# A change to a kernel

A Trainium2 kernel in raw Bass. Each change is traced through the code before it is run; then its result is given, and at the end why.

## The inputs

The reference program's inputs, by name, type and shape:

~~~text
x: float32 [4, 2048, 512]
ctx_1024: float32 [4, 154, 512]
g_xattn: float32 [1]
g_ffn: float32 [1]
L0_xattn_Wq: float32 [512, 512]
L0_xattn_Wk: float32 [512, 512]
L0_xattn_Wv: float32 [512, 512]
L0_xattn_Wo: float32 [512, 512]
L0_ffn_W_r: float32 [512, 512]
L0_ffn_W_k: float32 [512, 512]
L0_ffn_W_v: float32 [512, 512]
L0_ffn_mu_r: float32 [512]
L0_ffn_mu_k: float32 [512]
~~~

## The kernel

This version passes the check below. Parts that the changes do not touch are left out, as marked.

~~~python
from contextlib import ExitStack
import concourse.bass as bass
from concourse import mybir
F32 = mybir.dt.float32
F32R = mybir.dt.float32r
F16 = mybir.dt.float16
ALU = mybir.AluOpType
ACT = mybir.ActivationFunctionType
AX = mybir.AxisListType
HI, LO = 0, 1
PRODUCTS = ((HI, HI), (HI, LO), (LO, HI))
def flamingo_block(nc, x, ctx_columns, g_xattn, g_ffn, Wq, Wk, Wv, Wo, W_r, W_k, W_v, mu_r, mu_k, out):
    B, T, D = x.shape
    H = 16
    DH = D // H
    P = 128
    C = D // P
    G = H // 4
    N = 512
    TT = N // P
    BLOCKS = B * T // N
    PER_BATCH = T // N
    S = 154
    TAIL = 32
    OVER = P + TAIL - S
    SCALE = float(DH) ** -0.5
    EPS = 1e-5
# ... lines 28 to 30 left out
    k_scratch = nc.dram_tensor("k_scratch", [B, P, 2, G, P], F32, kind="Internal").ap()
    kt_scratch = nc.dram_tensor("kt_scratch", [P, 2, G, B * TAIL], F32, kind="Internal").ap()
    v_scratch = nc.dram_tensor("v_scratch", [B, P, 2, D], F16, kind="Internal").ap()
    vt_scratch = nc.dram_tensor("vt_scratch", [B, TAIL, 2, D], F16, kind="Internal").ap()
    with ExitStack() as ctx:
        def sb(name, shape, dt):
            return ctx.enter_context(nc.sbuf_tensor(name, shape, dt))
        def psum(name):
            return ctx.enter_context(nc.psum_tensor(name, [P, 512], F32))
        def sem(name):
            return ctx.enter_context(nc.semaphore(name))
        def as_loaded(name):
            with nc.sbuf_tensor(f"{name}_loaded", [P, 2, C, N], F32) as whole:
                return whole[:, LO, :, :]
        def parts(name):
            return as_loaded(name), sb(name, [P, 2, C, N], F32R)
# ... lines 47 to 51 left out
        with nc.sbuf_tensor("x2_before", [P, C * N], F32), nc.sbuf_tensor("x2", [P, C, N + 1], F32) as x2:
            pass
        buf2 = sb("buf2", [P, 2, C, N], F32R)
        sb("x2_end", [P, 2 * C], F32)
        buf3_loaded, buf3 = parts("buf3")
# ... lines 57 to 99 left out
        o_bank, d_bank = psum("o_bank"), psum("d_bank")
        g_bank = [psum(f"g_bank{n}") for n in range(2)]
# ... lines 102 to 133 left out
        mT_done, mT_ready = sem("mT_done"), sem("mT_ready")
# ... lines 135 to 144 left out
        xn2_last, x2_half = sem("xn2_last"), sem("x2_half")
        diff_last = [sem("diff_last01"), sem("diff_last23")]
        xk_mixed, xk_hi = sem("xk_mixed"), sem("xk_hi")
        xr_mixed, xr_hi = sem("xr_mixed"), sem("xr_hi")
        xk_lo, xr_lo = sem("xk_lo"), sem("xr_lo")
        k_done, k2_ready, k2_hi, k2_lo = (sem(n) for n in ("k_done", "k2_ready", "k2_hi", "k2_lo"))
        relu_ready = [sem("relu01_ready"), sem("relu23_ready")]
        out_last = sem("out_last")
        r_done, th_ready, v_done, u_ready, out_ready = (sem(n) for n in ("r_done", "th_ready", "v_done", "u_ready", "out_ready"))
        SCORE_UNITS = G * 5
        score_bank = [s_bank[n % 4] for _ in range(G) for n in range(5)]
        ROUNDS = [[(g, t) for t in range(3)] for g in range(3)] + [[(g, 3) for g in range(3)], [(3, t) for t in range(3)], [(3, 3)]]
        MAX_UNITS = 4 * len(ROUNDS)
        LAST = BLOCKS - 1
        xT_bank = [d_bank, s_bank[1], s_bank[2], s_bank[3]]
        x2_bank = [(o_bank, d_bank)[t % 2] for t in range(TT)]
        mT_bank = o_bank
        xk_bank = [(o_bank, d_bank)[c % 2] for c in range(C)]
        xr_bank = [d_bank, d_bank, o_bank, d_bank]
        K_BANK = R_BANK = V_BANK = WO_BANK = [g_bank[n] for n in (0, 1, 0, 1)]
        HALF = N // 2
        K_END = s_bank[0:2] + s_bank[3:4] + g_bank[0:1]
        R_END = [g_bank[1], d_bank, g_bank[1], d_bank]
        V_END = [s_bank[2], o_bank, s_bank[0], s_bank[1]]
        V3_END = s_bank[2]
        MIX_END = [s_bank[2], o_bank]
        X2_END = [o_bank, d_bank, d_bank, d_bank]
        Q_BANK = [g_bank[n] for n in (1, 0, 1, 0)]
        K_LOADS, V_LOADS = 7, 5
        early = ((Wk, buf1, buf1_loaded), (Wq, WqT, WqT_loaded), (Wv, buf2, buf2_loaded))
        late = ((Wo, WoT, WoT_loaded), (W_k, WkT2, WkT2_loaded), (W_v, WvT2, WvT2_loaded), (W_r, WrT, WrT_loaded))
        weights = early + late
        gate_of = {len(early): gate[:, 2:3], len(early) + 2: gate[:, 3:4]}
        EARLY_UNITS, ALL_UNITS = C * len(early), C * len(weights)
        def units(n):
            return range(C * n, C * n + C)
        ctx_loaded_at, ctx_parts = (buf3_loaded, xnT_loaded), (buf3, xnT)
        TILES, FIRST_TILE = (2, 3), (0, 2)
        KV = [(0, "k", g) for g in range(G)] + [(0, "v", m) for m in range(2)] + [
            (1, "k", 0), (1, "k", 1), (1, "v", 0), (1, "k", 2), (1, "v", 1), (1, "k", 3), (1, "v", 2)]
        KV_UNITS, FIRST_LATER = len(KV), G + 2
        LATER_STORES = [16 * (B - 1) if kind == "k" else 16 for _, kind, _ in KV[G + 2:]]
# ... lines 187 to 189 left out
        def v_stage(m):
            return place[:, (4, 7, 6)[m], :].bitcast(F16).rearrange("p (s n) -> p s n", s=2)
        def kv_place(u, part):
            item, kind, n = KV[u]
            if kind == "v":
                return v_stage(n)[:, part, :]
            return first_keys[:, part, n, :] if item == 0 else k_stage[:, n % 2, part, :]
        def kv_product(u):
            return kv_bank[u][:, 0:P * TILES[KV[u][0]]] if KV[u][1] == "k" else kv_bank[u][:, :]
        def w_part(u, part):
            return weights[u // C][1][:, part, u % C, :]
        def w_loaded(u):
            return weights[u // C][2][:, u % C, :]
        block = ctx.enter_context(nc.Block())
        def half(h):
            return slice(HALF * h, HALF * h + HALF)
        def halves(h):
            return LAST * C + C * h
        def wait_relu(eng, i, c):
            eng.wait_ge(relu_ready[c // 2], 2 * i + c % 2 + 1)
        def later(eng, semaphore, value):
            if not isinstance(value, int) or value > 0:
                eng.wait_ge(semaphore, value)
        @block.sync
        def _(sp):
            def load_weight(u, signal):
                sp.dma_start(w_loaded(u), weights[u // C][0][P * (u % C):P * (u % C) + P, :]).then_inc(signal, 16)
            def load_ctx(item):
                first, last = P * FIRST_TILE[item], P * (FIRST_TILE[item] + TILES[item])
                sp.dma_start(ctx_loaded_at[item][:, :, 0:last - first],
                             ctx_columns[:, first:last].rearrange("(c p) n -> p c n", p=P)).then_inc(ctx_loaded[item], 16)
            def load_first_keys():
                sp.wait_ge(kv_hi, G)
                sp.wait_ge(kv_lo, G)
                sp.wait_ge(consts_ready, 1)
                made = first_keys.bitcast(F32)
                sp.dma_start(k_all[:, :, 0:P].bitcast(F32), made[:, HI, :, P:2 * P]).then_inc(k_loaded, 16)
                sp.dma_start(k_all[:, :, P:S].bitcast(F32), made[:, HI, :, OVER:TAIL]).then_inc(k_loaded, 16)
                sp.dma_start(k_low[:, :, :].bitcast(F32), made[:, LO, :, P:2 * P]).then_inc(k_loaded, 16)
                for j in range(4):
                    rows = slice(DH * j, DH * j + DH)
                    sp.dma_start(k_tail[rows, :, :, j, :].bitcast(F32), made[rows, :, :, 0:TAIL]).then_inc(k_loaded, 16)
            def store_first_keys():
                sp.dma_start(kt_scratch, first_keys[:, :, :, 0:P].bitcast(F32)).then_inc(k_stored, 16)
                sp.dma_start(k_scratch[0], first_keys[:, :, :, P:2 * P].bitcast(F32)).then_inc(k_stored, 16)
            def load_first_values():
                sp.wait_ge(kv_hi, G + 2)
                sp.wait_ge(kv_lo, G + 2)
                for j in range(4):
                    rows = slice(DH * j, DH * j + DH)
                    sp.dma_start(v_tail[rows, :, :, j, :], v_stage(0)[0:TAIL, :, :].rearrange("r s (g j d) -> r s g j d", g=G, j=4)[:, :, :, j, :]).then_inc(v_loaded, 16)
                sp.dma_start(v_main[:, :, :], v_stage(1)).then_inc(v_loaded, 16)
            def store_first_values():
                sp.dma_start(vt_scratch.rearrange("b r s n -> (b r) s n"), v_stage(0)).then_inc(v_stored, 16)
                sp.dma_start(v_scratch[0], v_stage(1)).then_inc(v_stored, 16)
            def store_later(n):
                u = FIRST_LATER + n
                _, kind, m = KV[u]
                sp.wait_ge(kv_hi, u + 1)
                sp.wait_ge(kv_lo, u + 1)
                if kind == "k":
                    for b in range(1, B):
                        sp.dma_start(k_scratch[b, :, :, m, :], k_stage[:, m % 2, :, P * (b - 1):P * b].bitcast(F32)).then_inc(later_stored[n], 16)
                else:
                    sp.dma_start(v_scratch[m + 1], v_stage(m)).then_inc(later_stored[n], 16)
            def load_xa(i, t):
                sp.dma_start(xa[:, t, :], x_tiles[i, t]).then_inc(xa_loaded[t], 16)
            def load_x1(i, t):
                sp.dma_start(x1[:, t, :], x_tiles[i, t]).then_inc(x1_loaded[t], 16)
            def load_keys(i):
                later(sp, scores_done, i * SCORE_UNITS)
                b = i // PER_BATCH
                sp.dma_start(k_all[:, :, 0:P].bitcast(F32), k_scratch[b, :, HI, :, :]).then_inc(k_loaded, 16)
                sp.dma_start(k_all[:, :, P:S].bitcast(F32), kt_scratch[:, HI, :, bass.ds(b * TAIL + OVER, S - P)]).then_inc(k_loaded, 16)
                sp.dma_start(k_low[:, :, :].bitcast(F32), k_scratch[b, :, LO, :, :]).then_inc(k_loaded, 16)
                for j in range(4):
                    rows = slice(DH * j, DH * j + DH)
                    sp.dma_start(k_tail[rows, :, :, j, :].bitcast(F32), kt_scratch[rows, :, :, bass.ds(b * TAIL, TAIL)]).then_inc(k_loaded, 16)
            def load_values(i):
                later(sp, av_done, i * G)
                b = i // PER_BATCH
                for j in range(4):
                    rows = slice(DH * j, DH * j + DH)
                    sp.dma_start(v_tail[rows, :, :, j, :], vt_scratch[b].rearrange("r s (g j d) -> r s g j d", g=G, j=4)[:, :, :, j, :]).then_inc(v_loaded, 16)
                sp.dma_start(v_main[:, :, :], v_scratch[b]).then_inc(v_loaded, 16)
            def store_out(i, t):
                sp.wait_ge(out_ready, i * TT + t + 1)
                sp.dma_start(out_tiles[i, t], x1[:, t, :] if t < TT - 1 else kept).then_inc(out_stored[t], 16)
            def keep_x1(i):
                later(sp, out_stored[TT - 1], 16 * i)
                sp.wait_ge(xn2_last, i + 1)
                sp.dma_start(kept, x1[:, TT - 1, :]).then_inc(x1_kept, 16)
# ... lines 282 to 290 left out
            for n, m in enumerate((mu_r, mu_k)):
                sp.dma_start(mu[:, n, :], m.rearrange("(c p) -> p c", p=P), allow_slow_non_contiguous=True).then_inc(small_loaded, 16)
            for u in units(2):
                load_weight(u, early_loaded[u])
# ... lines 295 to 353 left out
        def _(pool):
            done = [0]
            def link(ins):
                done[0] += 1
                ins.then_inc(chain["pool"], 1)
                pool.wait_ge(chain["pool"], done[0])
# ... lines 360 to 387 left out
            def norm(which, i, t):
                n = i * TT + t + 1
                last = which == 1 and t == TT - 1
                pool.wait_ge(mean_ready[which], 2 * n)
                nc.gpsimd.tensor_tensor(ve[:, which, t:t + 1], mv[:, which, t, 1:2], eps[:, :], ALU.add).then_inc(var_eps_ready[which], 1)
                pool.wait_ge(var_eps_ready[which], n)
                nc.gpsimd.tensor_tensor(rstd[:, which, t:t + 1], ve[:, which, t:t + 1], minus_half[:, :], ALU.pow).then_inc(rstd_ready[which], 1)
                if last:
                    return
                pool.wait_ge(rstd_ready[which], n)
                nc.gpsimd.tensor_tensor(nb[:, which, t:t + 1], nm[:, which, t:t + 1], rstd[:, which, t:t + 1], ALU.mult).then_inc(norm_ready[which], 1)
            def first_column(i):
                later(pool, r_done, i * TT)
                later(pool, carry_ready, i)
                nc.gpsimd.tensor_tensor(x2[:, :, 0], carry[:, :], flag[:, bass.ds(i, 1)].to_broadcast([P, C]), ALU.mult).then_inc(x2_first, 1)
            def difference(i, t):
                pool.wait_ge(x2_ready, i * TT + t + 1)
                if t == 0:
                    pool.wait_ge(x2_first, i + 1)
                    pool.wait_ge(attn_hi, (i + 1) * G)
                tokens, before = slice(1 + P * t, 1 + P * t + P), slice(P * t, P * t + P)
                nc.gpsimd.tensor_tensor(diff[:, :, before], x2[:, :, tokens], x2[:, :, before], ALU.subtract).then_inc(diff_ready, 1)
            def q_low(i, g):
                pool.wait_ge(q_copied, i * G + g + 1)
                nc.gpsimd.tensor_tensor(buf4[:, LO, g, :], q32[g], buf4[:, HI, g, :].bitcast(F32), ALU.subtract).then_inc(q_lo, 1)
            def k2_square(i, c):
                wait_relu(pool, i, c)
                nc.gpsimd.tensor_tensor(k2[c % 2], k2[c % 2], k2[c % 2], ALU.mult).then_inc(k2_ready, 1)
            def k2_low(i, c):
                pool.wait_ge(k2_hi, i * C + c + 1)
                nc.gpsimd.tensor_tensor(buf1[:, LO, c, :], k2[c % 2], buf1[:, HI, c, :].bitcast(F32), ALU.subtract).then_inc(k2_lo, 1)
            def attn_low(i, g):
                pool.wait_ge(attn_hi, i * G + g + 1)
                nc.gpsimd.tensor_tensor(buf3[:, LO, g, :], attn32, buf3[:, HI, g, :].bitcast(F32), ALU.subtract).then_inc(attn_lo, 1)
            def output(i, t):
                if t == TT - 1:
                    pool.wait_ge(x1_kept, 16 * (i + 1))
                pool.wait_ge(u_ready, i * TT + t + 2)
                rows = x1[:, t, :] if t < TT - 1 else kept
                nc.gpsimd.tensor_tensor(rows, th[t % 2], rows, ALU.add).then_inc(out_ready, 1)
            def k2_parts(i):
                for c in range(C):
                    k2_square(i, c)
                    k2_low(i, c)
            def ctx_low_later():
                for m in range(TILES[1]):
                    parts, tokens = ctx_parts[1], slice(P * m, P * m + P)
                    pool.wait_ge(ctx_hi, FIRST_TILE[1] + m + 1)
                    nc.gpsimd.tensor_tensor(parts[:, LO, :, tokens], ctx_loaded_at[1][:, :, tokens], parts[:, HI, :, tokens].bitcast(F32),
                                            ALU.subtract).then_inc(ctx_lo_pool, 1)
            def weight_low(some):
                for u in some:
                    pool.wait_ge(w_hi, u + 1)
                    nc.gpsimd.tensor_tensor(w_part(u, LO), w_loaded(u), w_part(u, HI).bitcast(F32), ALU.subtract).then_inc(w_lo_pool, 1)
# ... lines 442 to 453 left out
            def step(i, ffn, pre):
# ... lines 455 to 483 left out
                difference(i, 2)
                pool.wait_ge(xk_mixed, (i + 1) * C)
                q_low(i + 1, 3)
                if ffn:
# ... lines 488 to 500 left out
            for h in range(2):
                for c in range(C):
                    n = halves(h) + c + 1
                    pool.wait_ge(relu_ready[0], 2 * LAST + C * h + c + 1)
                    nc.gpsimd.tensor_tensor(k2_end[c], k2_end[c], k2_end[c], ALU.mult).then_inc(k2_ready, 1)
                    pool.wait_ge(k2_hi, n)
# ... lines 507 to 512 left out
        def _(act):
            def high(dst, src, done):
                nc.scalar.activation(dst, src, ACT.Copy).then_inc(done, 1)
            def weight_high(u):
                if u < EARLY_UNITS:
                    act.wait_ge(early_loaded[u], 16)
                else:
                    act.wait_ge(late_loaded[u // C - 3], 16 * C)
                src = w_loaded(u)
                if u // C in gate_of:
                    act.wait_ge(dve_small, 3)
                    nc.scalar.activation(w_part(u, HI), src, ACT.Copy, scale=gate_of[u // C]).then_inc(w_hi, 1)
                else:
                    high(w_part(u, HI), src, w_hi)
            def ctx_high(item):
                act.wait_ge(ctx_loaded[item], 16)
                for m in range(TILES[item]):
                    tokens = slice(P * m, P * m + P)
                    high(ctx_parts[item][:, HI, :, tokens], ctx_loaded_at[item][:, :, tokens], ctx_hi)
# ... lines 532 to 547 left out
            def norm1(i, t):
                act.wait_ge(norm_ready[0], i * TT + t + 1)
                nc.scalar.activation(xa[:, t, :], xa[:, t, :], ACT.Identity, bias=nb[:, 0, t:t + 1],
                                     scale=rstd[:, 0, t:t + 1]).then_inc(xn1_ready, 1)
# ... lines 552 to 555 left out
            def norm2(i, t, pre):
                if t >= 2:
                    act.wait_ge(x2_done, i * TT + t - 1)
                elif pre:
                    act.wait_ge(xT_done, (i + 1) * TT + t + 1)
                act.wait_ge(norm_ready[1], i * (TT - 1) + t + 1)
                nc.scalar.activation(xn2[t % 2], x1[:, t, :], ACT.Identity, bias=nb[:, 1, t:t + 1],
                                     scale=rstd[:, 1, t:t + 1]).then_inc(xn2_ready, 1)
            def xT_high(i, t):
                act.wait_ge(xT_done, i * TT + t + 1)
                later(act, q_done, i * G)
                high(xnT[:, HI, :, P * t:P * t + P], xT_bank[t][:, :].rearrange("p (c n) -> p c n", c=C), xT_hi)
            def q_high(i, g, loop):
                act.wait_ge(q_done, i * G + g + 1)
                if loop:
                    act.wait_ge(scores_done, i * SCORE_UNITS)
                high(buf4[:, HI, g, :], Q_BANK[g][:, :], q_hi)
            def q_copy(i, g, loop):
                if g < 2:
                    act.wait_ge(xT_done, i * TT + g + 3)
                else:
                    act.wait_ge(q_lo, i * G + g - 1)
                nc.scalar.activation(q32[g], Q_BANK[g][:, :], ACT.Copy).then_inc(q_copied, 1)
            def q_split(i, g, loop):
                q_high(i, g, loop)
                q_copy(i, g, loop)
            def k2_high(i, c):
                act.wait_ge(k2_ready, i * C + c + 1)
                high(buf1[:, HI, c, :], k2[c % 2], k2_hi)
            def k_relu(i, c):
                act.wait_ge(k_done, i * C + c + 1)
                later(act, k2_lo, i * C)
                nc.scalar.activation(k2[c], K_BANK[c][:, :], ACT.Relu).then_inc(relu_ready[0], 1)
            def exps(i, g, n):
                m = 5 * g + n
                bank = score_bank[m]
                act.wait_ge(scores_done, i * SCORE_UNITS + m + 1)
                later(act, av_done, i * G + g)
                nc.scalar.activation(pq[:, n, HI, :], bank[:, :], ACT.Exp, scale=SCALE).then_inc(p_hi, 1)
                nc.scalar.activation(bank[:, :], bank[:, :], ACT.Exp, scale=SCALE).then_inc(p_full, 1)
            def tanh_r(i, t, bank=R_BANK):
                act.wait_ge(r_done, i * TT + t + 1)
                if t >= 2:
                    act.wait_ge(out_ready, i * TT + t - 1)
                else:
                    act.wait_ge(k2_lo, i * C + 1)
                    act.wait_ge(xr_mixed, i * C + 1)
                nc.scalar.activation(th[t % 2], bank[t][:, :], ACT.Tanh, scale=0.5).then_inc(th_ready, 1)
            def attn_high(i, g):
                act.wait_ge(attn32_ready, i * G + g + 1)
                high(buf3[:, HI, g, :], attn32, attn_hi)
            def x2_copy(i, t):
                act.wait_ge(x2_done, i * TT + t + 1)
                later(act, r_done, i * TT)
                dst, src = x2[:, :, 1 + P * t:1 + P * t + P], x2_bank[t][:, :].rearrange("p (c n) -> p c n", c=C)
                if t < TT - 1:
                    nc.scalar.activation(dst, src, ACT.Copy).then_inc(x2_ready, 1)
                else:
                    nc.scalar.activation(dst[:, 0:2, :], src[:, 0:2, :], ACT.Copy).then_inc(x2_half, 1)
                    nc.scalar.activation(dst[:, 2:4, :], src[:, 2:4, :], ACT.Copy).then_inc(x2_ready, 1)
            def mix_high(i, dst, c, src, mixed_ready, hi_ready):
                act.wait_ge(mixed_ready, i * C + c + 1)
                high(dst[:, HI, c, :], src[c][:, :], hi_ready)
            def xr_high(i, c):
                mix_high(i, buf2, c, xr_bank, xr_mixed, xr_hi)
            def xk_high(i, c):
                mix_high(i, buf3, c, xk_bank, xk_mixed, xk_hi)
            def mT_copy(i):
                act.wait_ge(mT_done, i + 1)
                high(mT[:, :], mT_bank[:, :], mT_ready)
            for t in range(TT):
                xT_high(0, t)
            act.wait_ge(small_loaded, 64)
            nc.scalar.activation(gate_tanh[:, 0:2], gate[:, 0:2], ACT.Tanh).then_inc(gates_ready, 1)
            for u in units(2):
                weight_high(u)
            late_highs = [u for n in (3, 4, 5, 6) for u in units(n)]
            for u in late_highs[:2]:
                weight_high(u)
            for g in range(G):
                q_split(0, g, False)
                for u in late_highs[3 * g + 2:3 * g + 5]:
                    weight_high(u)
            ctx_high(1)
            kv_high(G)
            for u in late_highs[3 * G + 2:]:
                weight_high(u)
            kv_high(G + 1)
            def step(i, ffn, pre):
                if ffn:
                    k_relu(i - 1, 0)
                    k_relu(i - 1, 1)
                    xr_high(i - 1, 0)
                mT_copy(i)
                if ffn:
                    k2_high(i - 1, 0)
                    xr_high(i - 1, 1)
                    xr_high(i - 1, 2)
                exps(i, 0, 0)
                exps(i, 0, 1)
                if ffn:
                    xr_high(i - 1, 3)
                    k2_high(i - 1, 1)
                exps(i, 0, 2)
                exps(i, 0, 3)
                if not ffn:
                    kv_high(FIRST_LATER)
                exps(i, 0, 4)
                if ffn:
                    k2_high(i - 1, 2)
                    tanh_r(i - 1, 0)
                    k2_high(i - 1, 3)
                else:
                    kv_high(FIRST_LATER + 1)
                for g in range(1, G):
                    exps(i, g, 0)
                    exps(i, g, 1)
                    attn_high(i, g - 1)
                    if not ffn and g == 3:
                        kv_high(KV_UNITS - 1)
# ... lines 676 to 711 left out
            step(BLOCKS - 1, True, False)
            def end_high(dst, h, c, mixed_ready, hi_ready):
                act.wait_ge(mixed_ready, halves(h) + c + 1)
                high(dst[:, HI, c, half(h)], MIX_END[c % 2][:, half(h)], hi_ready)
            def end_k_high(h, c):
                end_high(xk_end, h, c, xk_mixed, xk_hi)
            def end_r_high(h, c):
                end_high(xr_end, h, c, xr_mixed, xr_hi)
            def end_relu(h, c):
                act.wait_ge(k_done, halves(h) + c + 1)
                if h:
                    act.wait_ge(k2_lo, halves(0) + c + 1)
                nc.scalar.activation(k2_end[c], K_END[c][:, half(h)], ACT.Relu).then_inc(relu_ready[0], 1)
            def end_k2_high(h, c):
                act.wait_ge(k2_ready, halves(h) + c + 1)
                high(buf1[:, HI, c, half(h)], k2_end[c], k2_hi)
            def end_tanh(t):
                act.wait_ge(r_done, LAST * TT + t + 1)
                nc.scalar.activation(th_end[t], R_END[t][:, :], ACT.Tanh, scale=0.5).then_inc(th_ready, 1)
            def end_x2_copy(t):
                act.wait_ge(x2_done, LAST * TT + t + 1)
                later(act, r_done, LAST * TT)
                nc.scalar.activation(x2[:, :, 1 + P * t:1 + P * t + P],
                                     X2_END[t][:, :].rearrange("p (c n) -> p c n", c=C), ACT.Copy).then_inc(x2_ready, 1)
# ... lines 736 to 764 left out
        def _(dve):
            def low(dst, src, hi, done):
                nc.vector.tensor_tensor(dst, src, hi.bitcast(F32), ALU.subtract).then_inc(done, 1)
            dve.wait_ge(heads_ready, 1)
            nc.vector.tensor_copy(negsel[:, :, :].rearrange("p g n -> p (g n)"), place[:, 6, :]).then_inc(dve_small, 1)
            def weight_low(units):
                for u in units:
                    dve.wait_ge(w_hi, u + 1)
                    if u // C in gate_of:
                        nc.vector.scalar_tensor_tensor(w_part(u, LO), w_loaded(u), gate_of[u // C], w_part(u, HI).bitcast(F32),
                                                       ALU.mult, ALU.subtract).then_inc(w_lo, 1)
                    else:
                        low(w_part(u, LO), w_loaded(u), w_part(u, HI), w_lo)
            def ctx_low():
                for m in range(TILES[0]):
                    parts, tokens = ctx_parts[0], slice(P * m, P * m + P)
                    dve.wait_ge(ctx_hi, m + 1)
                    low(parts[:, LO, :, tokens], ctx_loaded_at[0][:, :, tokens], parts[:, HI, :, tokens], ctx_lo)
            def kv_low_part(u):
                dve.wait_ge(kv_hi, u + 1)
                if KV[u] == (0, "v", 0):
                    nc.vector.scalar_tensor_tensor(kv_place(u, LO), kv_product(u), mask[:, :], kv_place(u, HI),
                                                   ALU.mult, ALU.subtract).then_inc(kv_lo, 1)
                elif KV[u][1] == "v":
                    nc.vector.tensor_tensor(kv_place(u, LO), kv_product(u), kv_place(u, HI), ALU.subtract).then_inc(kv_lo, 1)
                else:
                    low(kv_place(u, LO), kv_product(u), kv_place(u, HI), kv_lo)
            def moments(which, i, t, src):
                nc.vector.bn_stats(stats[:, which, t, :], src).then_inc(bn_ready[which], 1)
                dve.wait_ge(bn_ready[which], i * TT + t + 1)
                nc.vector.tensor_scalar(nm[:, which, t:t + 1], stats[:, which, t, 1:2], stats[:, which, t, 4:5], -0.5,
                                        ALU.add, ALU.mult).then_inc(mean_ready[which], 1)
                nc.vector.bn_aggr(mv[:, which, t, :], stats[:, which, t, :]).then_inc(mean_ready[which], 1)
            def moments1(i, t):
                dve.wait_ge(xa_loaded[t], 16 * (i + 1))
                moments(0, i, t, xa[:, t, :])
# ... lines 801 to 814 left out
            def xT_low(i, t):
                dve.wait_ge(xT_hi, i * TT + t + 1)
                cols = slice(P * t, P * t + P)
                src = xT_bank[t][:, :].rearrange("p (c n) -> p c n", c=C)
                nc.vector.tensor_tensor(xnT[:, LO, :, cols], src, xnT[:, HI, :, cols].bitcast(F32), ALU.subtract).then_inc(xT_lo, 1)
            def reduce_max(i, r, heads=range(4)):
                (g, t), pairs = ROUNDS[r][0], len(ROUNDS[r])
                for j in heads:
                    if r == j == 0:
                        later(dve, mT_done, i)
                    dve.wait_ge(max_done, i * MAX_UNITS + 4 * r + j + 1)
                    scores = s_bank[j][:, 0:S * pairs].rearrange("p (n s) -> p n s", n=pairs)
                    column = TAIL * j + g
                    maxima = mm[:, t:t + pairs, column] if ROUNDS[r][-1][1] > t else mm[:, t, column:column + pairs]
                    nc.vector.reduce_max(maxima, scores, AX.X).then_inc(reduced, 1)
            def p_low(i, g, n):
                dve.wait_ge(p_full, i * SCORE_UNITS + 5 * g + n + 1)
                nc.vector.tensor_tensor(pq[:, n, LO, :], score_bank[5 * g + n][:, :], pq[:, n, HI, :], ALU.subtract).then_inc(p_lo, 1)
            def attend(i, g):
                n = i * G + g + 1
# ... lines 835 to 837 left out
                else:
                    later(dve, xr_mixed, i * C)
                nc.vector.transpose(attn32, d_bank[:, :]).then_inc(d_turned, 1)
                dve.wait_ge(d_turned, n)
                nc.vector.reciprocal(recip[:, :], attn32.rearrange("p (q r) -> p q r", r=32)[:, :, 0]).then_inc(recip_ready, 1)
                dve.wait_ge(recip_ready, n)
                nc.vector.transpose(attn32, recip[:, :, None].to_broadcast([P, N // 32, 32])).then_inc(recip_spread, 1)
                dve.wait_ge(recip_spread, n)
                nc.vector.tensor_tensor(attn32, o_bank[:, :], attn32, ALU.mult).then_inc(attn32_ready, 1)
            def k_relu(i, c, bank=K_BANK):
                dve.wait_ge(k_done, i * C + c + 1)
                dve.wait_ge(k2_lo, i * C + c - 1)
                nc.vector.tensor_scalar(k2[c % 2], bank[c][:, :], 0.0, None, ALU.max).then_inc(relu_ready[1], 1)
            def gated(i, t, bank):
                dve.wait_ge(th_ready, i * TT + t + 1)
                dve.wait_ge(v_done, i * TT + t + 1)
                nc.vector.scalar_tensor_tensor(th[t % 2], th[t % 2], 1.0, bank[:, :], ALU.add, ALU.mult).then_inc(u_ready, 1)
            def residual(i, t, whole=True):
                dve.wait_ge(x1_loaded[t], 16 * (i + 1))
                dve.wait_ge(wo_done, i * TT + t + 1)
                nc.vector.tensor_tensor(x1[:, t, :], WO_BANK[t][:, :], x1[:, t, :], ALU.add).then_inc(x1_ready, 1)
                if whole:
                    moments2(i, t)
            def moments2(i, t):
                dve.wait_ge(x1_ready, i * TT + t + 1)
                moments(1, i, t, x1[:, t, :])
            def norm2_last(i):
                t = TT - 1
                dve.wait_ge(rstd_ready[1], i * TT + t + 1)
                dve.wait_ge(x2_done, i * TT + t - 1)
                nc.vector.tensor_scalar(xn2[t % 2], x1[:, t, :], mv[:, 1, t, 0:1], rstd[:, 1, t:t + 1],
                                        ALU.subtract, ALU.mult).then_inc(xn2_last, 1)
            def difference_last(i, half):
                if half == 0:
                    dve.wait_ge(diff_ready, (i + 1) * (TT - 1))
                    dve.wait_ge(x2_half, i + 1)
                else:
                    dve.wait_ge(x2_ready, (i + 1) * TT)
                chunks = slice(2 * half, 2 * half + 2)
                nc.vector.tensor_tensor(diff[:, chunks, N - P:N], x2[:, chunks, N - P + 1:N + 1], x2[:, chunks, N - P:N],
                                        ALU.subtract).then_inc(diff_last[half], 1)
            def keep_carry(i):
                dve.wait_ge(x2_ready, (i + 1) * TT)
                dve.wait_ge(x2_first, i + 1)
                nc.vector.tensor_copy(carry[:, :], x2[:, :, N]).then_inc(carry_ready, 1)
            def mix_k(i, c):
                if c % 2 == 0:
                    dve.wait_ge(diff_last[c // 2], i + 1)
                if c >= 2:
                    dve.wait_ge(xk_lo, i * C + c - 1)
                nc.vector.scalar_tensor_tensor(xk_bank[c][:, :], diff[:, c, :], mu[:, 1, c:c + 1], x2[:, c, 0:N], ALU.mult, ALU.add).then_inc(xk_mixed, 1)
            def mix_r(i, c, queries=True):
                if c == 0:
                    dve.wait_ge(xk_lo, (i + 1) * C)
                elif c != 2:
                    dve.wait_ge(xr_lo, i * C + (c + 1) // 2)
                elif queries:
                    dve.wait_ge(mT_ready, i + 2)
                nc.vector.scalar_tensor_tensor(xr_bank[c][:, :], diff[:, c, :], mu[:, 0, c:c + 1], x2[:, c, 0:N], ALU.mult, ALU.add).then_inc(xr_mixed, 1)
            def mix_low(i, dst, c, src, hi_ready, lo_ready):
                dve.wait_ge(hi_ready, i * C + c + 1)
                low(dst[:, LO, c, :], src[c][:, :], dst[:, HI, c, :], lo_ready)
            def xr_low(i, c):
                mix_low(i, buf2, c, xr_bank, xr_hi, xr_lo)
            def xk_low(i, c):
                mix_low(i, buf3, c, xk_bank, xk_hi, xk_lo)
            for t in range(TT):
                xT_low(0, t)
            nc.vector.memset(recip[:, :], 0.0).then_inc(u_ready, 1)
            dve.wait_ge(gates_ready, 1)
            nc.vector.tensor_scalar(gate[:, 2:3], gate_tanh[:, 0:1], 1.0, None, ALU.mult).then_inc(dve_small, 1)
            nc.vector.tensor_scalar(gate[:, 3:4], gate_tanh[:, 1:2], 0.5, None, ALU.mult).then_inc(dve_small, 1)
            dve.wait_ge(dve_small, 3)
            dve.wait_ge(consts_ready, 1)
            dve.wait_ge(small_loaded, 64)
            weight_low(units(3)[:2])
            reduce_max(0, 0)
            weight_low(units(3)[2:])
            reduce_max(0, 1)
            reduce_max(0, 2)
            weight_low(units(5)[:1])
            reduce_max(0, 3)
            weight_low(units(5)[1:3])
            def step(i, ffn, pre):
                reduce_max(i, 4)
                if ffn:
                    mix_r(i - 1, 0)
                else:
                    kv_low_part(G)
                reduce_max(i, 5)
                if not ffn:
                    kv_low_part(G + 1)
                    weight_low(units(5)[3:])
                if ffn:
                    xr_low(i - 1, 0)
                    mix_r(i - 1, 1)
                    mix_r(i - 1, 2)
                    xr_low(i - 1, 1)
                    mix_r(i - 1, 3)
                    xr_low(i - 1, 2)
                    k_relu(i - 1, 2)
                p_low(i, 0, 0)
                if ffn:
                    xr_low(i - 1, 3)
                p_low(i, 0, 1)
                p_low(i, 0, 2)
                p_low(i, 0, 3)
                if not ffn:
                    kv_low_part(FIRST_LATER)
                p_low(i, 0, 4)
                if ffn:
                    k_relu(i - 1, 3)
                if not ffn:
                    kv_low_part(FIRST_LATER + 1)
                if pre:
                    moments1(i + 1, 0)
                    moments1(i + 1, 1)
                for g in range(1, G):
                    attend(i, g - 1)
                    p_low(i, g, 0)
                    p_low(i, g, 1)
                    if ffn and g == 2:
# ... lines 960 to 1009 left out
            def end_difference(part):
                dve.wait_ge(x2_ready, LAST * TT + 2)
                chunks = slice(2 * part, 2 * part + 2)
                nc.vector.tensor_tensor(diff[:, chunks, P:2 * P], x2[:, chunks, P + 1:2 * P + 1], x2[:, chunks, P:2 * P],
                                        ALU.subtract).then_inc(diff_last[part], 1)
            def end_mix(h, c, m, column, mixed_ready):
                dve.wait_ge(diff_ready, LAST * (TT - 1) + (1, 3)[h])
                dve.wait_ge(diff_last[c // 2], LAST + 1)
                if c >= 2:
                    dve.wait_ge((xr_lo, xk_lo)[column], halves(h) + c - 1)
                elif m > 1:
                    dve.wait_ge((xk_lo, xr_lo)[column], halves(h if column == 0 else h - 1) + c + 3)
                nc.vector.scalar_tensor_tensor(MIX_END[c % 2][:, half(h)], diff[:, c, half(h)], mu[:, column, c:c + 1],
                                               x2[:, c, half(h)], ALU.mult, ALU.add).then_inc(mixed_ready, 1)
            def end_k_mix(h, c):
                end_mix(h, c, 8 * h + c, 1, xk_mixed)
            def end_r_mix(h, c):
                end_mix(h, c, 8 * h + 4 + c, 0, xr_mixed)
            def end_low(dst, h, c, hi_ready, lo_ready):
                dve.wait_ge(hi_ready, halves(h) + c + 1)
                low(dst[:, LO, c, half(h)], MIX_END[c % 2][:, half(h)], dst[:, HI, c, half(h)], lo_ready)
            def end_k_low(h, c):
                end_low(xk_end, h, c, xk_hi, xk_lo)
            def end_r_low(h, c):
                end_low(xr_end, h, c, xr_hi, xr_lo)
            def end_gated(t):
                dve.wait_ge(th_ready, LAST * TT + t + 1)
                dve.wait_ge(v_done, LAST * TT + t + 1)
                nc.vector.scalar_tensor_tensor(th_end[t], th_end[t], 1.0, V_END[t][:, :], ALU.add, ALU.mult).then_inc(u_ready, 1)
# ... lines 1039 to 1074 left out
        def _(pe):
            def product(dst, stationary, moving, chunks, before=None):
                for c in range(chunks):
                    if before:
                        before(c)
                    for n, (s, m) in enumerate(PRODUCTS):
                        ins = nc.tensor.matmul(dst, stationary(s, c), moving(m, c), start=(c, n) == (0, 0),
                                               stop=(c, n) == (chunks - 1, len(PRODUCTS) - 1))
                return ins
            def transposed(dst, tiles):
                for n, tile in enumerate(tiles):
                    ins = nc.tensor.transpose(dst[:, P * n:P * n + P], tile, ident[:, :])
                return ins
            def cols(n):
                return slice(P * n, P * n + P)
            def rows(j):
                return slice(DH * j, DH * j + DH)
            def keys_or_values(u):
# ... lines 1093 to 1104 left out
                if kind == "k":
                    product(kv_product(u), lambda s, c: buf1[:, s, c, cols(n)], lambda m, c: ctx_parts[item][:, m, c, 0:P * TILES[item]], C,
                            (lambda c: pe.wait_ge(w_lo, c + 1)) if u == 0 else None).then_inc(kv_done, 1)
                else:
                    product(kv_product(u), lambda s, c: ctx_parts[item][:, s, c, cols(n)], lambda m, c: buf2[:, m, c, :], C).then_inc(kv_done, 1)
            for u in range(G):
                keys_or_values(u)
            def xT(i, t, loop):
                pe.wait_ge(xn1_ready, i * TT + t + 1)
                if loop and t == 0:
                    pe.wait_ge(attn32_ready, i * G - 1)
                elif loop:
                    pe.wait_ge(p_lo, i * SCORE_UNITS - 4 + t)
                transposed(xT_bank[t], [xa[:, t, cols(c)] for c in range(C)]).then_inc(xT_done, 1)
            def maxima(i, r):
# ... lines 1120 to 1126 left out
                for n, (g, t) in enumerate(ROUNDS[r]):
                    for j in range(4):
                        ins = nc.tensor.matmul(s_bank[j][:, S * n:S * n + S], buf4[rows(j), HI, g, cols(t)], k_all[rows(j), g, :],
                                               start=True, stop=True)
                        if n == len(ROUNDS[r]) - 1:
                            ins.then_inc(max_done, 1)
            def query(i, g, loop, before=None):
                if not loop:
                    later(pe, q_copied, g - 1)
                product(Q_BANK[g][:, :], lambda s, c: WqT[:, s, c, cols(g)], lambda m, c: xnT[:, m, c, :], C,
                        before).then_inc(q_done, 1)
            def maxima_transposed(i):
                pe.wait_ge(reduced, (i + 1) * MAX_UNITS)
                later(pe, x2_ready, i * TT - 1)
                transposed(mT_bank, [mm[:, t, :] for t in range(TT)]).then_inc(mT_done, 1)
            def head_scores(i, g):
# ... lines 1143 to 1151 left out
                for j in range(4):
                    nc.tensor.matmul(s_bank[j][:, :], negsel[rows(j), g, DH * j:DH * j + 1].to_broadcast([DH, P]), mT[rows(j), :],
                                     start=False, stop=True).then_inc(scores_done, 1)
            def tail_scores(i, g):
                pe.wait_ge(p_lo, i * SCORE_UNITS + 5 * g + 1)
                for k, (s, q) in enumerate(PRODUCTS):
                    nc.tensor.matmul(s_bank[0][:, :], k_tail[:, s, g, :, :].rearrange("p j s -> p (j s)"), buf4[:, q, g, :],
                                     start=k == 0, stop=False)
                nc.tensor.matmul(s_bank[0][:, :], negsel[:, g, :], mT[:, :], start=False, stop=True).then_inc(scores_done, 1)
            def values(i, g, pre):
                pe.wait_ge(p_lo, i * SCORE_UNITS + 5 * g + 5)
# ... lines 1163 to 1180 left out
                ins.then_inc(av_done, 1)
            def project(i, t, pre, before=None):
                def whole(c):
                    if before:
                        before(c)
                    if t == 0:
                        pe.wait_ge(attn_lo, i * G + c + 1)
# ... lines 1188 to 1193 left out
                else:
                    pe.wait_ge(th_ready, i * TT)
                product(WO_BANK[t][:, :], lambda s, c: buf3[:, s, c, cols(t)], lambda m, c: WoT[:, m, c, :], C, whole).then_inc(wo_done, 1)
            def x2_transposed(i, t):
                if t < TT - 1:
                    pe.wait_ge(xn2_ready, i * (TT - 1) + t + 1)
                else:
                    pe.wait_ge(xn2_last, i + 1)
                if t < 2:
                    pe.wait_ge(attn32_ready, (i + 1) * G)
                else:
                    pe.wait_ge(x2_ready, i * TT + t - 1)
                transposed(x2_bank[t], [xn2[t % 2][:, cols(c)] for c in range(C)]).then_inc(x2_done, 1)
            def ffn_k(i, columns, before=None):
                if columns == (0, 1):
                    pe.wait_ge(q_copied, (i + 1) * G + 4)
                else:
                    wait_relu(pe, i, columns[0] - 2)
                for e in range(C):
                    if before:
                        before(e)
                    pe.wait_ge(xk_lo, i * C + e + 1)
                    for c in columns:
                        if e == 0 and c == 1:
                            pe.wait_ge(u_ready, i * TT + 1)
                        for n, (s, m) in enumerate(PRODUCTS):
                            ins = nc.tensor.matmul(K_BANK[c][:, :], WkT2[:, s, e, cols(c)], buf3[:, m, e, :],
                                                   start=(e, n) == (0, 0), stop=(e, n) == (C - 1, len(PRODUCTS) - 1))
                        if e == C - 1:
                            ins.then_inc(k_done, 1)
            def ffn_r(i, t):
                if t < 2:
                    wait_relu(pe, i, t + 2)
                else:
                    pe.wait_ge(u_ready, i * TT + t)
                product(R_BANK[t][:, :], lambda s, c: buf2[:, s, c, cols(t)], lambda m, c: WrT[:, m, c, :], C,
                        (lambda c: pe.wait_ge(xr_lo, i * C + c + 1)) if t == 0 else None).then_inc(r_done, 1)
            def ffn_v(i, t, beside=None):
                if t == TT - 1:
                    pe.wait_ge(x1_ready, (i + 2) * TT)
                else:
                    pe.wait_ge(th_ready, i * TT + t + 1)
                v_product(i, t, V_BANK[t], beside)
            def v_product(i, t, bank, before=None):
                if t == 0:
                    pe.wait_ge(k2_lo, (i + 1) * C)
                product(bank[:, :], lambda s, c: buf1[:, s, c, cols(t)], lambda m, c: WvT2[:, m, c, :], C, before).then_inc(v_done, 1)
            def at(chunk, what):
                return lambda c: what() if c == chunk else None
            for t in range(TT):
                if t in (1, 2):
                    pe.wait_ge(kv_lo, t + 1)
                xT(0, t, False)
            pe.wait_ge(w_lo, 2 * C)
            pe.wait_ge(xT_hi, TT)
# ... lines 1249 to 1347 left out
            def end_x2_transposed(t):
                if t < TT - 1:
                    pe.wait_ge(xn2_ready, LAST * (TT - 1) + t + 1)
                else:
                    pe.wait_ge(xn2_last, LAST + 1)
                if t < 2:
                    pe.wait_ge(attn32_ready, BLOCKS * G)
                else:
                    pe.wait_ge(x2_ready, LAST * TT + t)
                transposed(X2_END[t], [xn2[t % 2][:, cols(c)] for c in range(C)]).then_inc(x2_done, 1)
            def end_k(h, before):
                if h == 0:
                    pe.wait_ge(x1_ready, LAST * TT + 3)
                else:
                    pe.wait_ge(relu_ready[0], 2 * LAST + C)
                for e in range(C):
                    before(e)
                    pe.wait_ge(xk_lo, halves(h) + e + 1)
                    for c in range(C):
                        for n, (s, m) in enumerate(PRODUCTS):
# ... lines 1368 to 1371 left out
            def end_r(t):
                if t == 0:
                    pe.wait_ge(x1_ready, BLOCKS * TT)
                elif t == 1:
                    pe.wait_ge(x2_ready, BLOCKS * TT)
                else:
                    pe.wait_ge(th_ready, LAST * TT + t - 1)
                product(R_END[t][:, :], lambda s, c: xr_end[:, s, c, cols(t)], lambda m, c: WrT[:, m, c, :], C,
                        lambda c: pe.wait_ge(xr_lo, halves(t // 2) + c + 1)).then_inc(r_done, 1)
            def end_v(t):
                if t < 2:
                    pe.wait_ge(xr_lo, halves(1) + C)
                else:
                    pe.wait_ge(relu_ready[0], 2 * LAST + C + t - 1)
                product(V_END[t][:, :], lambda s, c: buf1[:, s, c, cols(t)], lambda m, c: WvT2[:, m, c, :], C,
                        lambda c: pe.wait_ge(k2_lo, halves(t // 2) + c + 1)).then_inc(v_done, 1)
# ... lines 1388 to 1401 left out
NAMES = ("x", "ctx_1024", "g_xattn", "g_ffn", "L0_xattn_Wq", "L0_xattn_Wk", "L0_xattn_Wv", "L0_xattn_Wo",
         "L0_ffn_W_r", "L0_ffn_W_k", "L0_ffn_W_v", "L0_ffn_mu_r", "L0_ffn_mu_k")
def kernel(**inputs):
# ... lines 1405 to 1409 left out
    for name in NAMES:
# ... lines 1411 to 1417 left out
        args.append(nc.dram_tensor(f"in_{name}", a.shape, mybir.dt.from_np(a.dtype), kind="ExternalInput").ap())
    out = nc.dram_tensor("out_0", arrays["in_x"].shape, F32, kind="ExternalOutput").ap()
# ... lines 1420 to 1422 left out
~~~

## The check

Each version is built for the chip and then run in the instruction-level simulator with its race detector on. The run must end, and the outputs must be finite and agree with the reference within bounds. A version can fail by a data race, a semaphore race, a deadlock, NaN or inf, wrong values, a read of memory that it has not written, or a refusal by the build. The simulator fills memory that was never written with NaN and refuses most reads of bytes that still belong to an earlier tile.

## Change 1, to the kernel above

~~~diff
--- before.py
+++ after.py
@@ -160,7 +160,8 @@
         x2_bank = [(o_bank, d_bank)[t % 2] for t in range(TT)]
         mT_bank = o_bank
         xk_bank = [(o_bank, d_bank)[c % 2] for c in range(C)]
-        xr_bank = [d_bank, d_bank, o_bank, d_bank]
+        xr_bank = [d_bank, g_bank[1], o_bank, d_bank]
+        XR_COUNT = (1, 2, 4, 3)
         K_BANK = R_BANK = V_BANK = WO_BANK = [g_bank[n] for n in (0, 1, 0, 1)]
         HALF = N // 2
         K_END = s_bank[0:2] + s_bank[3:4] + g_bank[0:1]
@@ -613,13 +614,12 @@
                 else:
                     nc.scalar.activation(dst[:, 0:2, :], src[:, 0:2, :], ACT.Copy).then_inc(x2_half, 1)
                     nc.scalar.activation(dst[:, 2:4, :], src[:, 2:4, :], ACT.Copy).then_inc(x2_ready, 1)
-            def mix_high(i, dst, c, src, mixed_ready, hi_ready):
-                act.wait_ge(mixed_ready, i * C + c + 1)
-                high(dst[:, HI, c, :], src[c][:, :], hi_ready)
             def xr_high(i, c):
-                mix_high(i, buf2, c, xr_bank, xr_mixed, xr_hi)
+                act.wait_ge(xr_mixed, i * C + XR_COUNT[c])
+                high(buf2[:, HI, c, :], xr_bank[c][:, :], xr_hi)
             def xk_high(i, c):
-                mix_high(i, buf3, c, xk_bank, xk_mixed, xk_hi)
+                act.wait_ge(xk_mixed, i * C + c + 1)
+                high(buf3[:, HI, c, :], xk_bank[c][:, :], xk_hi)
             def mT_copy(i):
                 act.wait_ge(mT_done, i + 1)
                 high(mT[:, :], mT_bank[:, :], mT_ready)
@@ -646,15 +646,15 @@
                     k_relu(i - 1, 0)
                     k_relu(i - 1, 1)
                     xr_high(i - 1, 0)
-                mT_copy(i)
-                if ffn:
                     k2_high(i - 1, 0)
                     xr_high(i - 1, 1)
+                mT_copy(i)
+                if ffn:
+                    xr_high(i - 1, 3)
                     xr_high(i - 1, 2)
                 exps(i, 0, 0)
                 exps(i, 0, 1)
                 if ffn:
-                    xr_high(i - 1, 3)
                     k2_high(i - 1, 1)
                 exps(i, 0, 2)
                 exps(i, 0, 3)
@@ -886,21 +886,24 @@
                 if c >= 2:
                     dve.wait_ge(xk_lo, i * C + c - 1)
                 nc.vector.scalar_tensor_tensor(xk_bank[c][:, :], diff[:, c, :], mu[:, 1, c:c + 1], x2[:, c, 0:N], ALU.mult, ALU.add).then_inc(xk_mixed, 1)
-            def mix_r(i, c, queries=True):
+            def mix_r(i, c):
                 if c == 0:
                     dve.wait_ge(xk_lo, (i + 1) * C)
-                elif c != 2:
-                    dve.wait_ge(xr_lo, i * C + (c + 1) // 2)
-                elif queries:
+                elif c == 1:
+                    dve.wait_ge(relu_ready[0], 2 * i + 2)
+                elif c == 2:
                     dve.wait_ge(mT_ready, i + 2)
+                else:
+                    dve.wait_ge(xr_lo, i * C + 1)
                 nc.vector.scalar_tensor_tensor(xr_bank[c][:, :], diff[:, c, :], mu[:, 0, c:c + 1], x2[:, c, 0:N], ALU.mult, ALU.add).then_inc(xr_mixed, 1)
-            def mix_low(i, dst, c, src, hi_ready, lo_ready):
-                dve.wait_ge(hi_ready, i * C + c + 1)
-                low(dst[:, LO, c, :], src[c][:, :], dst[:, HI, c, :], lo_ready)
             def xr_low(i, c):
-                mix_low(i, buf2, c, xr_bank, xr_hi, xr_lo)
+                dve.wait_ge(xr_hi, i * C + XR_COUNT[c])
+                if c == 3:
+                    dve.wait_ge(xr_mixed, i * C + XR_COUNT[2])
+                low(buf2[:, LO, c, :], xr_bank[c][:, :], buf2[:, HI, c, :], xr_lo)
             def xk_low(i, c):
-                mix_low(i, buf3, c, xk_bank, xk_hi, xk_lo)
+                dve.wait_ge(xk_hi, i * C + c + 1)
+                low(buf3[:, LO, c, :], xk_bank[c][:, :], buf3[:, HI, c, :], xk_lo)
             for t in range(TT):
                 xT_low(0, t)
             nc.vector.memset(recip[:, :], 0.0).then_inc(u_ready, 1)
@@ -929,16 +932,16 @@
                     kv_low_part(G + 1)
                     weight_low(units(5)[3:])
                 if ffn:
+                    mix_r(i - 1, 1)
                     xr_low(i - 1, 0)
-                    mix_r(i - 1, 1)
+                    mix_r(i - 1, 3)
                     mix_r(i - 1, 2)
                     xr_low(i - 1, 1)
-                    mix_r(i - 1, 3)
-                    xr_low(i - 1, 2)
+                    xr_low(i - 1, 3)
                     k_relu(i - 1, 2)
                 p_low(i, 0, 0)
                 if ffn:
-                    xr_low(i - 1, 3)
+                    xr_low(i - 1, 2)
                 p_low(i, 0, 1)
                 p_low(i, 0, 2)
                 p_low(i, 0, 3)
@@ -1209,6 +1212,8 @@
                     pe.wait_ge(q_copied, (i + 1) * G + 4)
                 else:
                     wait_relu(pe, i, columns[0] - 2)
+                    if columns == (3,):
+                        pe.wait_ge(xr_lo, i * C + XR_COUNT[1])
                 for e in range(C):
                     if before:
                         before(e)
@@ -1227,7 +1232,7 @@
                 else:
                     pe.wait_ge(u_ready, i * TT + t)
                 product(R_BANK[t][:, :], lambda s, c: buf2[:, s, c, cols(t)], lambda m, c: WrT[:, m, c, :], C,
-                        (lambda c: pe.wait_ge(xr_lo, i * C + c + 1)) if t == 0 else None).then_inc(r_done, 1)
+                        (lambda c: pe.wait_ge(xr_lo, i * C + max(XR_COUNT[:c + 1]))) if t == 0 else None).then_inc(r_done, 1)
             def ffn_v(i, t, beside=None):
                 if t == TT - 1:
                     pe.wait_ge(x1_ready, (i + 2) * TT)
~~~

### Trace

1. The diff, hunk by hunk.
 - `xr_bank` becomes `[d_bank, g_bank[1], o_bank, d_bank]`, so chunk 1 moves to `g_bank[1]`. `XR_COUNT = (1, 2, 4, 3)` is new.
 - ACT: `mix_high` goes; `xr_high` waits `xr_mixed` at `XR_COUNT[c]`; `xk_high` is written out.
 - ACT `step`: the order becomes xr_high 0, k2_high 0, xr_high 1, mT_copy, xr_high 3, xr_high 2, exps.
 - DVE: `mix_r` loses `queries`. Chunk 1 waits `relu_ready[0]`, chunk 3 waits `xr_lo` at 1. `mix_low` goes. `xr_low` waits `xr_hi` at `XR_COUNT[c]`, and chunk 3 also waits `xr_mixed` at 4.
 - DVE `step`: mix 0, reduce_max 5, mix 1, low 0, mix 3, mix 2, low 1, low 3, k_relu 2, p_low(0,0), low 2.
 - PE: `ffn_k` for `(3,)` gains a wait on `xr_lo`; `ffn_r(i, 0)` waits on the maximum of a prefix of `XR_COUNT`.

2. Do the counts name the right chunk? DVE issues the mixes as 0, 1, 3, 2, so `xr_mixed` reaches 4i+1, 4i+2, 4i+3, 4i+4 for those chunks. `XR_COUNT` gives chunk 0→1, 1→2, 2→4, 3→3, which is the same. ACT issues highs 0, 1, 3, 2, and DVE issues lows 0, 1, 3, 2. All three sequences agree. For block 0 (step 1) the values are 1, 2, 3, 4; for block 5 they are 21, 22, 23, 24; every block adds four to each semaphore, so the last ordinary block, LAST-1, ends at 4*LAST. `halves(0)` is `LAST * C`, so the end code starts from the right base. Each semaphore's increments here come from one engine, and the Trainium skill gives VectorE and ScalarE strict FIFO queues.

3. Is `g_bank[1]` free when mix 1 writes it? `K_BANK` is g0, g1, g0, g1, so `ffn_k(i, (0, 1))` leaves chunk 1 in `g_bank[1]`. ACT reads it in `k_relu(i, 1)` and increments `relu_ready[0]`, two per block. `dve.wait_ge(relu_ready[0], 2 * i + 2)` is 2 for block 0 and 12 for block 5, exactly the second relu. That relu waited `k_done` for the last matmul of chunk 1. The earlier query products in `g_bank[1]` are behind `pe.wait_ge(q_copied, (i + 1) * G + 4)`, which precedes `ffn_k` (0, 1). The write is ordered on both sides.

4. Who next writes `g_bank[1]`? `ffn_k` (2,) writes `g_bank[0]`. `ffn_k` (3,) writes `g_bank[1]` and now waits `xr_lo` at 4i+2, the low of chunk 1. That low waited `xr_hi` at 4i+2, so ACT's read is over too. `ffn_r(i, 1)` comes after `wait_relu(pe, i, 3)`, which itself needs K chunk 3. A cross-engine overlap would be a PSUM collision in the Trainium skill's account; the new PE wait separates the engines.

5. Is `d_bank` safe for mix 3? It holds chunk 0 until ACT high 0 and DVE low 0 have read it. `dve.wait_ge(xr_lo, i * C + 1)` is low 0, which waited for high 0. Low 0 is issued before mix 3, so the wait can be met. High 3 waits `xr_mixed` at 4i+3, after mix 3 rather than mix 0 or 1. Closed on both the write and the read.

6. Is `o_bank` safe for mix 2? It holds the transposed maxima. With argument i-1 the wait is `mT_ready` at i+1, which is the increment of `mT_copy(i)`. High 2 waits 4i+4 (in the argument's own i), the mix just issued.

7. Does moving `mT_copy` behind `xr_high(i - 1, 1)` make a cycle? ACT needs mix 1; DVE issues mix 1 after `reduce_max(i, 5)` and with only the relu wait. ACT issues both relus before any of this. Mix 2, which needs mT, comes after mix 1, low 0 and mix 3. Low 0 needs high 0, already ahead of mT_copy on ACT. Then mT_copy runs, then high 3 on mix 3, then high 2 on mix 2. `maxima_transposed` needs all of `reduced`, given by `reduce_max(i, 5)`, which precedes mix 1. These edges have no loop.

8. Does `k2_high(i - 1, 0)` ahead of mT_copy close a loop? It needs Pool's square, which waits `wait_relu(pool, i, 0)`, the first ACT relu of the step. Pool's `step` is partly left out, so what precedes the square there cannot be seen; the printed helper names nothing from mT. `k_relu(i - 1, 2)` on DVE needs `k2_lo` at 1, hence this high, which is now earlier.

9. Can the new PE wait hang? `ffn_k` (3,) needs low 1, and low 1 follows mix 2 on DVE, which needs `mT_ready`, so PE must have issued `maxima_transposed(i)` earlier. The PE `step` is left out, so the placement is not visible. The printed consumer of chunk 3, `k_relu(i - 1, 3)`, stands after `p_low(i, 0, 4)`, after the tail scores. That fits a product issued later than the transposes but does not prove it. `ffn_k` (2,) has no such wait, and its consumer `k_relu` 2 comes after low 1, so no loop arises there.

10. When does PE reuse `o_bank` and `d_bank`? `values(i, 0)` waits `p_lo` at 5, given by `p_low(i, 0, 4)`. Low 2 lies between p_low(0,0) and p_low(0,1), low 3 is earlier still, so both reads precede that increment in DVE's FIFO. Low 2 waited `xr_hi` at 4, so ACT's high 2 is over as well. The rest of `values` is left out.

11. Does `ffn_r` read only finished parts of `buf2`? The prefix maxima are 1, 2, 4, 4. At c=2 PE waits for all four lows, covering the late chunk 2; at c=3 chunk 3 is done. Tiles t = 1 to 3 follow in PE order. `xr_lo` implies the HI part, since each low waited its high.

12. Other dependents. `tanh_r` waits `xr_mixed` at 1, still mix 0, and ACT has by then passed 4 in high 2. The printed part of `attend` waits a whole-block total, `i * C`, unchanged. `diff` and `x2` are overwritten only behind `r_done` through `x2_copy`, which follows all the lows. The extra `xr_mixed` wait in low 3 asks for mix 2, issued two instructions earlier.

13. Operands. `mix_r` reads two SBUF tensors and a pointer scalar and writes fp32 PSUM; `xr_low` reads one PSUM and one SBUF tensor, within the Trainium skill's limit of one PSUM tensor input. No storage is added. No printed call uses `queries`, `mix_low` or `mix_high` after the change.

14. Weighing. No fault follows from the printed lines. The riskiest new access is mix 1 in `g_bank[1]`: `relu_ready[0]` at `2 * i + 2` closes it before, and `pe.wait_ge(xr_lo, i * C + XR_COUNT[1])` after. The residual doubt is the unseen place of `ffn_k` (3,) relative to `maxima_transposed`, where a wrong order would be a deadlock. The forecast is a pass.

Verdict before the run: it passes the check (chance of passing: 79 in 100).

### Result

The version passed the check. It also gave the right result on a Trainium2 chip.

## Why change 1 passed

A near version failed with a data race:

~~~text
RaceCondition: Single-core race (core 0)
WRITE(buf2) without proper synchronization with prior op READ(x2) which is DVE instruction #185, but this WRITE is only synchronized with DVE instructions through #184.
[cut]
~~~

From that version to this one:

~~~diff
--- before.py
+++ after.py
@@ -899,4 +899,6 @@
             def xr_low(i, c):
                 dve.wait_ge(xr_hi, i * C + XR_COUNT[c])
+                if c == 3:
+                    dve.wait_ge(xr_mixed, i * C + XR_COUNT[2])
                 low(buf2[:, LO, c, :], xr_bank[c][:, :], buf2[:, HI, c, :], xr_lo)
             def xk_low(i, c):
~~~

The break point is storage, not PSUM. The `with` around `x2_before` and `x2` closes before `buf2` is made, so `buf2` reuses their bytes. `x2_before` takes 8192 bytes per partition, which is the HI half; the LO half lies on `x2`. The message confirms that a `buf2` write meets an `x2` read.

`xr_low(i, 3)` writes LO bytes 6144 to 8192. `x2` rows are 513 words, so chunk 2 starts at 4104 and `mix_r(i, 2)` reads up to 6152: the last two tokens are shared. The new order issues mix 3, mix 2, low 1, low 3. `xr_hi` at `i * C + XR_COUNT[3]`, the third increment, vouches only for the mixes up to mix 3 (0, 1 and 3), issued before mix 2. `dve.wait_ge(xr_mixed, i * C + XR_COUNT[2])`, the fourth increment, covers mix 2.

Without it the near version raced: DVE #185 is likely mix 2 and #184 mix 3. The rule comes from the message: DVE issue order alone does not order this write after the earlier read. In the old order low 3 came last, and its `xr_hi` wait at 4 followed all four mixes.

The other lows hold against the mixes' reads: low 0 touches `x2` chunk 0, low 1 chunks 0 and 1, and low 2 chunks 1 and 2, all behind their own high waits.

The trace in hindsight. The outcome was reached without the deciding cause. Step 12 is false: "`diff` and `x2` are overwritten only behind `r_done` through `x2_copy`". The LO half of `buf2` lies on `x2`, so every `xr_low` overwrites part of it, before `r_done`. Step 12 saw the added wait but gave it no purpose. Step 14 therefore ranked mix 1 in `g_bank[1]` as the riskiest access; the riskiest is `xr_low(i, 3)` over the end of `x2` chunk 2.

The recounted waits in steps 2 to 6, 10 and 11 hold. Steps 8, 9 and 10 leaned on left-out Pool, PE `step` and `values` lines. The pass settles the doubt in step 9 about a deadlock for the checked run.

To carry over. When writes to a buffer are reordered, work out from the allocation which other tensor shares its bytes, with unequal row lengths included. Then check that each moved write waits for the last earlier reader of those bytes, even on the same engine.
